# A change to a kernel

A Trainium2 kernel in raw Bass. Each change is traced through the code before it is run; then its result is given, and at the end why.

## The inputs

The reference program's inputs, by name, type and shape:

~~~text
x: float32 [3327, 256]
adj: float32 [3327, 3327]
L0_gnn_W: float32 [256, 256]
L0_gnn_b: float32 [256]
L0_ffn_gate_w: float32 [256, 8]
L0_ffn_gate_b: float32 [8]
L0_ffn_w1: float32 [8, 256, 1024]
L0_ffn_b1: float32 [8, 1024]
L0_ffn_w2: float32 [8, 1024, 256]
L0_ffn_b2: float32 [8, 256]
L1_gnn_W: float32 [256, 256]
L1_gnn_b: float32 [256]
L1_ffn_ln1_g: float32 [256]
L1_ffn_ln1_b: float32 [256]
L1_ffn_ln2_g: float32 [256]
L1_ffn_ln2_b: float32 [256]
L1_ffn_wq: float32 [256, 256]
L1_ffn_bq: float32 [256]
L1_ffn_wk: float32 [256, 256]
L1_ffn_bk: float32 [256]
L1_ffn_wv: float32 [256, 256]
L1_ffn_bv: float32 [256]
L1_ffn_wo: float32 [256, 256]
L1_ffn_bo: float32 [256]
L1_ffn_router_w: float32 [256, 8]
L1_ffn_router_b: float32 [8]
L1_ffn_w1: float32 [8, 256, 1024]
L1_ffn_b1: float32 [8, 1024]
L1_ffn_w2: float32 [8, 1024, 256]
L1_ffn_b2: float32 [8, 256]
~~~

## The kernel

This version passes the check below. Parts that the changes do not touch are left out, as marked.

~~~python
import numpy as np
from contextlib import ExitStack
import concourse.bass as bass
from concourse import mybir
F32 = mybir.dt.float32
F32R = mybir.dt.float32r
BF16 = mybir.dt.bfloat16
I32 = mybir.dt.int32
ALU = mybir.AluOpType
ACT = mybir.ActivationFunctionType
AX = mybir.AxisListType
ds = bass.ds
TOKENS, D, HID, EXPERTS, HEADS = 3327, 256, 1024, 8, 8
P = 128
DK = D // HEADS
NT = -(-TOKENS // P)
NP = NT * P
KT = D // P
HT = HID // P
LAST = TOKENS - (NT - 1) * P
CHUNK = 256
NCH = NP // CHUNK
HALF = NT // 2
TOP_K = 2
CAPACITY = int(np.ceil(TOKENS * 1.6 / EXPERTS))
HG = HEADS // 4
ZERO_COLS = 4096
# ... lines 28 to 35 left out
def named(name):
    NAMES.append(name)
    return f"{name}_{len(NAMES)}"
class Count:
# ... lines 40 to 44 left out
    def settle(self, eng):
        eng.wait_ge(self.sem, self.value)
def constants(nc, m, t, s):
# ... lines 48 to 52 left out
    with nc.sbuf_tensor(named("adj_rows"), [P, 2, NP], F32) as adj_rows, \
            nc.sbuf_tensor(named("zeros"), [P, ZERO_COLS], F32) as zeros, \
            nc.sbuf_tensor(named("iota_i"), [P, 64], I32) as iota_i, \
# ... lines 56 to 94 left out
        def _(sp):
            sp.dma_start(m.x[:], t["x"]).then_inc(x_loaded, 16)
            with sp.Fori(0, NT // 2) as i:
                for k in range(2):
                    sp.wait_ge(rows_summed, i * 2 + k + 1)
                    sp.dma_start(adj_rows[:, k, :], t["adj"][ds(i * 2 * P + k * P, P), :]).then_inc(rows_loaded[k], 16)
            sp.wait_ge(x_loaded, 16)
        @block.vector
        def _(dve):
            dve.sem_inc(rows_summed, 2)
# ... lines 105 to 120 left out
def inverse_roots(nc, m, s):
    guard, rooted = s("guarded"), s("rooted")
    with nc.sbuf_tensor(named("deg_tmp"), [P, 4, NT], F32) as tmp, nc.Block() as block:
# ... lines 124 to 138 left out
def normalise(nc, m, s, src, dst):
    stats, rooted, applied = s("stats"), s("var_rooted"), s("applied")
    with nc.sbuf_tensor(named("bn_st"), [P, NT, 6], F32) as st, nc.sbuf_tensor(named("bn_mv"), [P, NT, 2], F32) as mv, \
            nc.sbuf_tensor(named("bn_rs"), [P, NT], F32) as rs, nc.sbuf_tensor(named("bn_nb"), [P, NT], F32) as nb, \
            nc.sbuf_tensor(named("bn_vr"), [P, NT], F32) as vr, \
            nc.Block() as block:
        @block.vector
        def _(dve):
# ... lines 147 to 155 left out
            dve.scalar_tensor_tensor(nb[:], mv[:, :, 0], -1.0, rs[:], ALU.mult, ALU.mult).then_inc(applied, 1)
# ... lines 157 to 170 left out
def transposed_products(nc, m, s, src, products, take_act, take_dve, n_psum, affine=None, tail_sp=None):
    turned, copied, multiplied = s("turned"), s("copied"), s("multiplied")
    act_took, dve_took = s("act_took"), s("dve_took")
    with nc.sbuf_tensor(named("xt"), [P, 2, KT, P], F32) as xt, nc.psum_tensor(named("ps_turn"), [P, 2, 512], F32) as ps_turn, \
            nc.psum_tensor(named("ps_prod"), [P, 2, n_psum, 512], F32) as ps, nc.Block() as block:
        @block.tensor
        def _(pe):
            def turn(k):
                if k >= 2:
                    pe.wait_ge(copied, k - 1)
                for j in range(KT):
                    last = pe.transpose(ps_turn[:, k % 2, j * P:(j + 1) * P], src[:, k, j * P:(j + 1) * P], m.ident[:])
                last.then_inc(turned, 1)
# ... lines 184 to 195 left out
        def _(act):
            def copy(k):
# ... lines 198 to 200 left out
                for j in range(KT):
                    if affine:
                        last = act.activation(xt[:, k % 2, j, :], ps_turn[:, k % 2, j * P:(j + 1) * P], ACT.Identity,
                                              bias=affine[1][:, j:j + 1], scale=affine[0][:, j:j + 1])
                if not affine:
                    last = act.activation(xt[:, k % 2].rearrange("p j n -> p (j n)"), ps_turn[:, k % 2, 0:D], ACT.Copy)
                last.then_inc(copied, 1)
# ... lines 208 to 224 left out
def graph_layer(nc, m, t, s, w, dis, bias, relu):
    with nc.sbuf_tensor(named("y_hi"), [P, NT, D], F32R) as y_hi, nc.sbuf_tensor(named("y_lo"), [P, NT, D], F32R) as y_lo:
        def products(pe, xt, ps):
            for j in range(KT):
                last = pe.matmul(ps[:, 0, 0:D], xt[:, j, :], w[:, j, :], start=j == 0, stop=j == KT - 1)
            return last
        def take_act(act, k, ps, took):
            act.activation(y_hi[:, k, :], ps[:, 0, 0:D], ACT.Copy, scale=dis[:, k:k + 1]).then_inc(took, 1)
        def take_dve(dve, k, ps, act_took, took):
            dve.wait_ge(act_took, k + 1)
            dve.scalar_tensor_tensor(y_lo[:, k, :], ps[:, 0, 0:D], dis[:, k:k + 1], y_hi[:, k, :].bitcast(F32),
                                     ALU.mult, ALU.subtract).then_inc(took, 1)
        transposed_products(nc, m, s, m.xhat, products, take_act, take_dve, 1)
        loaded = [s("adj_loaded0"), s("adj_loaded1")]
        hi_made, lo_made, used = s("hi_made"), s("lo_made"), s("halves_used")
        summed, taken, chain = s("chunk_summed"), s("chunk_taken"), s("taking")
        with nc.sbuf_tensor(named("adj_raw"), [P, 2, HALF * CHUNK], F32) as raw, \
                nc.sbuf_tensor(named("adj_hi"), [P, 2, HALF, CHUNK], F32R) as hi, \
                nc.sbuf_tensor(named("adj_lo"), [P, 2, HALF, CHUNK], F32R) as lo, \
                nc.sbuf_tensor(named("gnn_tmp"), [P, 2, D], F32) as tmp, \
                nc.psum_tensor(named("ps_gnn"), [P, 2, 512], F32) as ps, nc.Block() as block:
            @block.sync
            def _(sp):
                with sp.Fori(0, NCH) as c:
                    for k in range(2):
                        sp.wait_ge(lo_made, c * 2 + k + 1)
                        sp.dma_start(raw[:, k, :], t["adjT"][ds(c, 1), k].rearrange("a p n -> p (a n)")).then_inc(loaded[k], 16)
            @block.scalar
            def _(act):
                def split_hi(c, k):
                    act.wait_ge(loaded[k], c * 16 + 16)
                    if k == 0:
                        act.wait_ge(used, c + 1)
                    else:
                        act.wait_ge(summed, c * 2 + 2)
# ... lines 260 to 263 left out
                act.wait_ge(hi_made, 2 * NCH)
            @block.tensor
            def _(pe):
                pe.sem_inc(used, 1)
                pe.sem_inc(summed, 2)
                with pe.Fori(0, NCH) as c:
                    for k in range(2):
                        pe.wait_ge(hi_made, c * 2 + k + 1)
                        pe.wait_ge(lo_made, c * 2 + k + 3)
                        for i in range(2):
                            if k == 0:
                                pe.wait_ge(taken, c * 2 + i + 1)
                            for j in range(HALF):
                                rows = slice(i * P, (i + 1) * P)
# ... lines 278 to 281 left out
                                last = pe.matmul(out, lo[:, k, j, rows], y_hi[:, n, :], start=False, stop=n == NT - 1)
                            if k == 1:
                                last.then_inc(summed, 1)
                        if k == 0:
                            last.then_inc(used, 1)
            @block.vector
            def _(dve):
                dve.sem_inc(lo_made, 2)
                dve.sem_inc(taken, 2)
# ... lines 291 to 294 left out
                def take(c):
                    for i in range(2):
                        xs = m.x[:, ds(c * 2 + i, 1), :].rearrange("p a d -> p (a d)")
                        dve.wait_ge(summed, c * 2 + i + 3)
                        dve.scalar_tensor_tensor(tmp[:, i, :], ps[:, i, 0:D], dis[:, ds(c * 2 + i, 1)], bias,
                                                 ALU.mult, ALU.add).then_inc(taken, 1)
                        dve.wait_ge(taken, c * 2 + i + 3)
                        if relu:
                            dve.scalar_tensor_tensor(xs, tmp[:, i, :], 0.0, xs, ALU.max, ALU.add).then_inc(chain, 1)
                        else:
                            dve.tensor_tensor(xs, tmp[:, i, :], xs, ALU.add).then_inc(chain, 1)
# ... lines 306 to 313 left out
def mixture_routes(nc, m, s, bias, top, capacity, chunks, slot_sets, weights):
    c_act, c_dve, c_pe = s("route_exp"), s("route_dve"), s("route_sums")
    with ExitStack() as ctx:
        def sb(name, shape, dt=F32):
            return ctx.enter_context(nc.sbuf_tensor(named("rt_" + name), shape, dt))
        hots = [sb(f"choice{k}", [P, NT, EXPERTS]) for k in range(top)]
        prob, key, mask = sb("prob", [P, NT, EXPERTS]), sb("key", [P, NT, EXPERTS]), sb("mask", [P, NT, EXPERTS])
        rank, best, total = sb("rank", [P, NT, EXPERTS]), sb("best", [P, NT]), sb("total", [P, NT])
# ... lines 322 to 327 left out
        ps = ctx.enter_context(nc.psum_tensor(named("ps_rank"), [P, 2, 512], F32))
# ... lines 329 to 336 left out
        def _(dve):
# ... lines 338 to 356 left out
            for k in range(top):
# ... lines 358 to 360 left out
                if k + 1 < top:
                    do(dve.scalar_tensor_tensor(prob[:], hots[k][:], -4.0, prob[:], ALU.mult, ALU.add))
            def ranks():
                mask_at.append(c.value)
                dve.wait_ge(c_pe, len(mask_at))
                do(dve.memset(carry[:, 0, :], 0.0))
                for k in range(NT):
                    do(dve.tensor_tensor(carry[:, k + 1, :], carry[:, k, :],
                                         ps[:, 1, k * EXPERTS:(k + 1) * EXPERTS], ALU.add))
                do(dve.tensor_tensor(rank[:], carry[:, 0:NT, :],
                                     ps[:, 0, 0:W].rearrange("p (t e) -> p t e", e=EXPERTS), ALU.add))
            do(dve.tensor_tensor(mask[:], hots[0][:], hots[1][:], ALU.add))
            do(dve.tensor_tensor(mask[:], mask[:], over_experts(m.real[:]), ALU.mult))
            ranks()
            if capacity is not None:
                do(dve.scalar_tensor_tensor(key[:], rank[:], float(capacity), mask[:], ALU.is_lt, ALU.mult))
                do(dve.tensor_tensor(key[:], key[:], by_expert(up), ALU.mult))
                do(dve.tensor_reduce(best[:], key[:], AX.X, ALU.max))
                do(dve.tensor_scalar(weights[0][:], best[:], 0.0, None, ALU.is_gt))
                do(dve.tensor_tensor(mask[:], key[:], over_experts(best[:]), ALU.is_equal))
                do(dve.tensor_tensor(mask[:], mask[:], over_experts(weights[0][:]), ALU.mult))
# ... lines 382 to 385 left out
            do(dve.tensor_tensor(steps[:], carry[:, NT, :].rearrange("p (e a) -> p e a", a=1).broadcast_to([P, EXPERTS, NCH]),
                                 m.multiples[:].rearrange("p (a n) -> p a n", a=1).broadcast_to([P, EXPERTS, NCH]), ALU.is_gt))
            do(dve.tensor_reduce(full[:], steps[:], AX.X, ALU.add))
            do(dve.memset(ends[:, 0:1], 0.0))
            for e in range(EXPERTS):
                do(dve.tensor_tensor(ends[:, e + 1:e + 2], ends[:, e:e + 1], full[:, e:e + 1], ALU.add))
            do(dve.tensor_tensor(owner[:], ends[:, 1:].rearrange("p (a e) -> p a e", a=1).broadcast_to([P, chunks, EXPERTS]),
                                 m.iota[:, 0:chunks].rearrange("p (n a) -> p n a", a=1).broadcast_to([P, chunks, EXPERTS]), ALU.is_le))
            do(dve.tensor_reduce(owner_f[:], owner[:], AX.X, ALU.add))
            do(dve.tensor_scalar(m.owner[:, 0:chunks], owner_f[:], float(EXPERTS - 1), None, ALU.min))
            do(dve.tensor_scalar(base[:], ends[:, 0:EXPERTS], float(CHUNK), None, ALU.mult))
            do(dve.tensor_tensor(rank[:], rank[:], by_expert(base[:]), ALU.add))
            do(dve.tensor_scalar(fine[:], ok[:], -1.0, 1.0, ALU.mult, ALU.add))
            for n, (hot, (put, get)) in enumerate(zip(rows_of, slot_sets)):
                do(dve.tensor_tensor(key[:], hot[:], rank[:], ALU.mult))
                do(dve.tensor_reduce(best[:], key[:], AX.X, ALU.add))
                do(dve.scalar_tensor_tensor(total[:], m.token_f[:], float(chunks * CHUNK + n * NP), best[:],
                                            ALU.add, ALU.subtract))
                do(dve.tensor_tensor(total[:], total[:], fine[:], ALU.mult))
                do(dve.tensor_tensor(put[:], total[:], best[:], ALU.add))
                do(dve.tensor_scalar(get[:], best[:], float(chunks * CHUNK - 1), None, ALU.min))
        @block.scalar
        def _(act):
            act.wait_ge(c_dve, 3)
            act.activation(prob[:], key[:], ACT.Exp).then_inc(c_act, 1)
        @block.tensor
        def _(pe):
            for r in range(rounds):
# ... lines 414 to 416 left out
                pe.matmul(ps[:, 1, 0:W], m.ones[:], flat, start=True, stop=True).then_inc(c_pe, 1)
def mixture_scatter(nc, m, s, rows, slots, puts):
    sent = s("rows_sent")
    with nc.Block() as block:
        @block.gpsimd
        def _(pool):
            for put in puts:
                for k in range(NT):
                    pool.indirect_dma_start(out=slots, out_offset=bass.IndirectOffsetOnAxis(put[:, k:k + 1], 0),
                                            in_=rows[:, k, :], in_offset=None).then_inc(sent, 16)
            pool.wait_ge(sent, 16 * NT * len(puts))
def expert_layers(nc, m, t, s, layer, chunks, slots, results):
# ... lines 429 to 433 left out
    TT = CHUNK // P
    with ExitStack() as ctx:
        def sb(name, shape, dt=F32):
            return ctx.enter_context(nc.sbuf_tensor(named("ex_" + name), shape, dt))
        w1, w2 = sb("w1", [P, 2, KT * HID]), sb("w2", [P, 2, HT * D])
        b1, b2 = sb("b1", [P, 2, HT]), sb("b2", [P, 2, D])
        rows, rows_t = sb("rows", [P, 2, TT, D]), sb("rows_t", [P, KT, CHUNK])
        hid, res = sb("hid", [P, HT, CHUNK]), sb("res", [P, 2, TT, D])
        ps_t = ctx.enter_context(nc.psum_tensor(named("ps_ex_t"), [P, KT, 512], F32))
        ps_h = ctx.enter_context(nc.psum_tensor(named("ps_ex_h"), [P, 4, 512], F32))
        ps_o = ctx.enter_context(nc.psum_tensor(named("ps_ex_o"), [P, TT, 512], F32))
        block = ctx.enter_context(nc.Block())
        @block.sync
        def _(sp):
            with sp.Fori(0, chunks // 2) as i:
                for k in range(2):
                    n = i * 2 + k
                    sp.wait_ge(out_made, n + 1)
                    e = sp.value_load(m.owner[0:1, ds(n, 1)], min_val=0, max_val=EXPERTS - 1)
                    sp.dma_start(rows[:, k], slots[ds(i * 2 * CHUNK + k * CHUNK, CHUNK), :].rearrange("(a p) d -> p a d", p=P)).then_inc(loaded[k], 16)
                    sp.dma_start(w1[:, k, :], w1_d[ds(e, 1)].rearrange("a p n -> (a p) n")).then_inc(loaded[k], 16)
                    sp.dma_start(b1[:, k, :], b1_d[ds(e, 1)].rearrange("a p n -> (a p) n")).then_inc(loaded[k], 16)
                    sp.dma_start(b2[:, k, :], b2_d[ds(e, 1)].rearrange("a p n -> (a p) n")).then_inc(loaded[k], 16)
                    sp.dma_start(w2[:, k, :], w2_d[ds(e, 1)].rearrange("a p n -> (a p) n")).then_inc(loaded[k], 16)
        @block.tensor
        def _(pe):
            with pe.Fori(0, chunks // 2) as i:
                for k in range(2):
# ... lines 462 to 464 left out
                    for a in range(TT):
                        for j in range(KT):
                            last = pe.transpose(ps_t[:, j, a * P:(a + 1) * P], rows[:, k, a, j * P:(j + 1) * P], m.ident[:])
                    last.then_inc(turned, 1)
                    pe.wait_ge(copied, n + 2)
                    for h in range(HT):
                        pe.wait_ge(hidden, n * HT + h + 1)
                        for j in range(KT):
                            last = pe.matmul(ps_h[:, h % 4, 0:CHUNK], w1[:, k, j * HID + h * P:j * HID + (h + 1) * P],
                                             rows_t[:, j, :], start=j == 0, stop=j == KT - 1)
                        last.then_inc(hidden_ps, 1)
                    pe.wait_ge(out_made, n + 2)
                    pe.wait_ge(hidden, n * HT + HT + 4)
                    for a in range(TT):
                        for h in range(HT):
                            last = pe.matmul(ps_o[:, a, 0:D], hid[:, h, a * P:(a + 1) * P],
                                             w2[:, k, h * D:(h + 1) * D], start=h == 0, stop=h == HT - 1)
                    last.then_inc(out_ps, 1)
        @block.scalar
        def _(act):
            act.sem_inc(copied, 1)
            act.sem_inc(hidden, 4)
            with act.Fori(0, chunks // 2) as i:
                for k in range(2):
                    n = i * 2 + k
                    act.wait_ge(turned, n + 1)
                    act.activation(rows_t[:], ps_t[:, :, 0:CHUNK], ACT.Copy).then_inc(copied, 1)
                    act.wait_ge(out_ps, n + 1)
                    for h in range(HT):
                        act.wait_ge(hidden_ps, n * HT + h + 1)
                        act.activation(hid[:, h, :], ps_h[:, h % 4, 0:CHUNK], ACT.Gelu, bias=b1[:, k, h:h + 1]).then_inc(hidden, 1)
        @block.vector
        def _(dve):
            dve.sem_inc(out_ps, 1)
            dve.sem_inc(out_made, 2)
            with dve.Fori(0, chunks // 2) as i:
                for k in range(2):
# ... lines 502 to 504 left out
                    dve.tensor_tensor(res[:, k], ps_o[:, :, 0:D], b2[:, k, :].rearrange("p (a d) -> p a d", a=1).broadcast_to([P, TT, D]),
                                      ALU.add).then_inc(out_made, 1)
            dve.wait_ge(out_made, chunks + 2)
        @block.gpsimd
        def _(pool):
            pool.sem_inc(res_free, 2)
            with pool.Fori(0, chunks // 2) as i:
                for k in range(2):
                    n = i * 2 + k
                    pool.wait_ge(out_made, n + 3)
                    pool.dma_start(results[ds(i * 2 * CHUNK + k * CHUNK, CHUNK), :].rearrange("(a p) d -> p a d", p=P),
                                   res[:, k]).then_inc(stored[k], 16)
                    pool.wait_ge(stored[k], i * 16 + 16)
                    pool.sem_inc(res_free, 1)
def mixture_gather(nc, m, s, results, gets, weights, x):
    RING = 4
    come = [s(f"row_come{k}") for k in range(RING)]
    added = s("row_added")
    with nc.sbuf_tensor(named("got"), [P, RING, D], F32) as got, nc.Block() as block:
        jobs = [(k, c) for k in range(NT) for c in range(len(gets))]
        @block.gpsimd
        def _(pool):
            for n, (k, c) in enumerate(jobs):
                if n >= RING:
                    pool.wait_ge(added, n - RING + 1)
                pool.indirect_dma_start(out=got[:, n % RING, :], out_offset=None, in_=results,
                                        in_offset=bass.IndirectOffsetOnAxis(gets[c][:, k:k + 1], 0)).then_inc(come[n % RING], 16)
        @block.vector
        def _(dve):
            for n, (k, c) in enumerate(jobs):
                dve.wait_ge(come[n % RING], 16 * (n // RING) + 16)
                if n:
                    dve.wait_ge(added, n)
                dve.scalar_tensor_tensor(x[:, k, :], got[:, n % RING, :], weights[c][:, k:k + 1], x[:, k, :],
                                         ALU.mult, ALU.add).then_inc(added, 1)
            dve.wait_ge(added, len(jobs))
def gate_logits(nc, m, s, src, w):
    def products(pe, xt, ps):
        for j in range(KT):
            last = pe.matmul(ps[:, 0, 0:EXPERTS], xt[:, j, :], w[:, j, :], start=j == 0, stop=j == KT - 1)
        return last
    def take_act(act, k, ps, took):
        act.activation(m.logits[:, k, :], ps[:, 0, 0:EXPERTS], ACT.Copy).then_inc(took, 1)
    def take_dve(dve, k, ps, act_took, took):
        dve.sem_inc(took, 1)
    transposed_products(nc, m, s, src, products, take_act, take_dve, 1)
def mixture(nc, m, t, s, layer, src, gate, bias, capacity, chunks, slots, results, x):
    n_rows = TOP_K if capacity is None else 1
    with ExitStack() as ctx:
        def sb(name, shape, dt=F32):
            return ctx.enter_context(nc.sbuf_tensor(f"mx{layer}_" + name, shape, dt))
        slot_sets = [(sb(f"put{c}", [P, NT], I32), sb(f"get{c}", [P, NT], I32)) for c in range(n_rows)]
        weights = [sb(f"weight{c}", [P, NT]) for c in range(n_rows)]
        gate_logits(nc, m, s, src, gate)
        mixture_routes(nc, m, s, bias, TOP_K, capacity, chunks, slot_sets, weights)
        mixture_scatter(nc, m, s, src, slots, [put for put, _ in slot_sets])
        expert_layers(nc, m, t, s, layer, chunks, slots, results)
        mixture_gather(nc, m, s, results, [get for _, get in slot_sets], weights, x)
def add_rows(nc, m, s, row):
    done = s("row_added_all")
    with nc.Block() as block:
        @block.vector
        def _(dve):
            dve.tensor_tensor(m.x[:], m.x[:], m.rows[:, row:row + 1, :].broadcast_to([P, NT, D]), ALU.add).then_inc(done, 1)
            dve.wait_ge(done, 1)
def keep_x(nc, m, s):
    stored = s("x_stored")
    with nc.Block() as block:
        @block.sync
        def _(sp):
            sp.dma_start(m.x_kept, m.x[:].rearrange("p t d -> p (t d)")).then_inc(stored, 16)
            sp.wait_ge(stored, 16)
def project(nc, m, t, s):
    loaded, kept = s("qkv_loaded"), [s("qk_kept0"), s("qk_kept1")]
    G = 2 * HG
    with nc.sbuf_tensor(named("wqk"), [P, 2, KT, D], F32) as wqk, nc.sbuf_tensor(named("wv"), [P, KT, D], F32) as wv, \
            nc.sbuf_tensor(named("qk_hi"), [P, 2, G, P], F32R) as hi, nc.sbuf_tensor(named("qk_lo"), [P, 2, G, P], F32R) as lo:
        with nc.Block() as block:
            @block.sync
            def _(sp):
                sp.dma_start(wqk[:, 0], t["wq"]).then_inc(loaded, 16)
                sp.dma_start(wqk[:, 1], t["wk"]).then_inc(loaded, 16)
                sp.dma_start(wv[:], t["wv"]).then_inc(loaded, 16)
                sp.wait_ge(loaded, 48)
        def products(pe, xt, ps):
            for g in range(G):
                for j in range(KT):
                    pe.matmul(ps[:, 0, g * P:(g + 1) * P], wqk[:, g // HG, j, g % HG * P:(g % HG + 1) * P], xt[:, j, :],
                              start=j == 0, stop=j == KT - 1)
            for j in range(KT):
                last = pe.matmul(ps[:, 1, 0:D], xt[:, j, :], wv[:, j, :], start=j == 0, stop=j == KT - 1)
            return last
        def take_act(act, k, ps, took):
            if k >= 2:
                act.wait_ge(kept[k % 2], k // 2 * 32)
            for g in range(G):
                last = act.activation(hi[:, k % 2, g, :], ps[:, 0, g * P:(g + 1) * P], ACT.Identity,
                                      bias=m.cols[:, 4 + g:5 + g])
            last.then_inc(took, 1)
        def take_dve(dve, k, ps, act_took, took):
            dve.tensor_tensor(m.xhat[:, k, :], ps[:, 1, 0:D], m.rows[:, 4, :], ALU.add)
            dve.wait_ge(act_took, k + 1)
            for g in range(G):
                last = dve.scalar_tensor_tensor(lo[:, k % 2, g, :], ps[:, 0, g * P:(g + 1) * P], m.cols[:, 4 + g:5 + g],
                                                hi[:, k % 2, g, :].bitcast(F32), ALU.add, ALU.subtract)
            last.then_inc(took, 1)
        def store(sp, act_took, dve_took):
            for k in range(NT):
                sp.wait_ge(act_took, k + 1)
                sp.wait_ge(dve_took, k + 1)
                for n, part in enumerate((hi, lo)):
                    sp.dma_start(m.qk[n, :, :, k * P:(k + 1) * P].rearrange("g p n -> p g n"),
                                 part[:, k % 2].bitcast(F32)).then_inc(kept[k % 2], 16)
            for k in range(2):
                sp.wait_ge(kept[k], 16 * NT)
        transposed_products(nc, m, s, m.xhat, products, take_act, take_dve, 2,
                            affine=(m.cols[:, 0:2], m.cols[:, 2:4]), tail_sp=store)
# ... lines 622 to 659 stand in the diff
            def load_queries(hg, b, par):
                sp.wait_ge(scored, hg * NCH * NT + 2 * NT if isinstance(b, int) else b * NT + (hg * NCH + 1) * NT)
                for r, part in enumerate((0, 1, 0)):
                    sp.dma_start(qst[r * DK:(r + 1) * DK, par, :, :].bitcast(F32),
                                 m.qk[part, hg, :, ds(b * CHUNK, CHUNK)].rearrange("(h p) n -> p h n", p=DK)).then_inc(q_loaded[par], 16)
            for hg in range(HG):
                load_queries(hg, 0, 0)
# ... lines 667 to 699 stand in the diff
                if k == 0:
                    pe.wait_ge(rows_made, g + 1)
                for h in range(FOUR):
# ... lines 703 to 730 stand in the diff
                    elif par == 0:
# ... lines 732 to 805 stand in the diff
    keep_x(nc, m, s)
    normalise(nc, m, s, m.x, m.x)
    normalise(nc, m, s, m.x, m.xhat)
    project(nc, m, t, s)
    add_rows(nc, m, s, 5)
    attend(nc, m, t, s)
def second_mixture(nc, m, t, s):
    normalise(nc, m, s, m.x, m.xhat)
    scaled, loaded = s("ln2_scaled"), s("x_back")
    with nc.sbuf_tensor(named("x_back"), [P, NT, D], F32) as back, nc.Block() as block:
        @block.sync
        def _(sp):
            sp.dma_start(back[:].rearrange("p t d -> p (t d)"), m.x_kept).then_inc(loaded, 16)
        @block.vector
        def _(dve):
            dve.tensor_tensor(m.xhat[:], m.xhat[:], m.rows[:, 2:3, :].broadcast_to([P, NT, D]), ALU.mult).then_inc(scaled, 1)
            dve.wait_ge(scaled, 1)
            dve.tensor_tensor(m.xhat[:], m.xhat[:], m.rows[:, 3:4, :].broadcast_to([P, NT, D]), ALU.add).then_inc(scaled, 1)
            dve.wait_ge(loaded, 16)
            dve.tensor_tensor(m.x[:], m.x[:], back[:], ALU.add).then_inc(scaled, 1)
            dve.wait_ge(scaled, 3)
    mixture(nc, m, t, s, 1, m.xhat, m.router, m.bias8[:, 1, :], CAPACITY, MOE1_CHUNKS, m.slots1, m.results1, m.x)
class Memory:
    def __init__(self, nc, ctx):
        def sb(name, shape, dt=F32):
            return ctx.enter_context(nc.sbuf_tensor("k_" + name, shape, dt))
        def dram(name, shape):
            return nc.dram_tensor(name, shape, F32).ap()
        self.x, self.xhat = sb("x", [P, NT, D]), sb("xhat", [P, NT, D])
        self.ident, self.ident_b = sb("ident", [P, P]), sb("ident_b", [P, P], BF16)
        self.ones, self.before = sb("ones", [P, P]), sb("before", [P, P])
        self.real, self.token, self.token_f = sb("real", [P, NT]), sb("token", [P, NT], I32), sb("token_f", [P, NT])
        self.iota, self.falling = sb("iota", [P, 64]), sb("falling", [P, EXPERTS])
        self.multiples = sb("multiples", [P, NCH])
        self.deg, self.dis0, self.dis1 = sb("deg", [P, NT]), sb("dis0", [P, NT]), sb("dis1", [P, NT])
        self.wg0, self.wg1 = sb("wg0", [P, KT, D]), sb("wg1", [P, KT, D])
        self.gate, self.router = sb("gate", [P, KT, EXPERTS]), sb("router", [P, KT, EXPERTS])
        self.rows, self.cols = sb("rows", [P, N_ROWS, D]), sb("cols", [P, N_COLS])
        self.bias8, self.logits = sb("bias8", [P, 2, EXPERTS]), sb("logits", [P, NT, EXPERTS])
        self.owner = sb("owner", [P, 64], I32)
        self.slots0 = dram("slots0", [MOE0_CHUNKS * CHUNK + TOP_K * NP, D])
        self.slots1 = dram("slots1", [MOE1_CHUNKS * CHUNK + NP, D])
        self.results0, self.results1 = dram("results0", [MOE0_CHUNKS * CHUNK, D]), dram("results1", [MOE1_CHUNKS * CHUNK, D])
        self.x_kept, self.qk = dram("x_kept", [P, NT * D]), dram("qk_parts", [2, 2 * HG, P, NP])
def program(nc, t, out, phases="gnn0 moe0 gnn1 att moe1"):
    NAMES.clear()
    with ExitStack() as ctx:
        used = [0]
        def stage():
            stack = ExitStack()
            def sem(name):
                used[0] += 1
                return stack.enter_context(nc.semaphore(f"{name}_{used[0]}"))
            return stack, sem
        m = Memory(nc, ctx)
        stack, s = stage()
        with stack:
            constants(nc, m, t, s)
        stack, s = stage()
        with stack:
            inverse_roots(nc, m, s)
        if "gnn0" in phases:
            stack, s = stage()
            with stack:
                normalise(nc, m, s, m.x, m.xhat)
                graph_layer(nc, m, t, s, m.wg0, m.dis0, m.rows[:, 0, :], False)
        if "moe0" in phases:
            stack, s = stage()
            with stack:
                normalise(nc, m, s, m.x, m.xhat)
                mixture(nc, m, t, s, 0, m.xhat, m.gate, m.bias8[:, 0, :], None, MOE0_CHUNKS, m.slots0, m.results0, m.x)
        if "gnn1" in phases:
            stack, s = stage()
            with stack:
                normalise(nc, m, s, m.x, m.xhat)
                graph_layer(nc, m, t, s, m.wg1, m.dis1, m.rows[:, 1, :], True)
        if "att" in phases:
            stack, s = stage()
            with stack:
                attention(nc, m, t, s)
# ... lines 886 to 897 left out
def host_layout(inputs):
    g = {k: np.asarray(v) for k, v in inputs.items()}
    x = np.zeros((NP, D), np.float32)
    x[:TOKENS] = g["x"]
    adj = np.zeros((NP, NP), np.float32)
    adj[:TOKENS, :TOKENS] = g["adj"]
    a = {"x": x.reshape(NT, P, D).transpose(1, 0, 2), "adj": adj,
         "adjT": adj.reshape(NCH, CHUNK, 2, HALF, P).transpose(0, 2, 4, 3, 1).reshape(NCH, 2, P, HALF * CHUNK)}
# ... lines 906 to 911 left out
    rows = ("L0_gnn_b", "L1_gnn_b", "L1_ffn_ln2_g", "L1_ffn_ln2_b", "L1_ffn_bv", "L1_ffn_bo")
    a["rows"] = np.broadcast_to(np.stack([g[n] for n in rows]), (P, N_ROWS, D))
# ... lines 914 to 922 left out
def kernel(**inputs):
# ... lines 924 to 927 left out
    t = {n: nc.dram_tensor(n, a.shape, F32, kind="ExternalInput").ap() for n, a in arrays.items()}
    out = nc.dram_tensor("out", (P, NT, D), F32, kind="ExternalOutput").ap()
    program(nc, t, out)
    r = run_bass_kernel_spmd(nc, [arrays], core_ids=[0])
    return r.results[0]["out"].transpose(1, 0, 2).reshape(NP, D)[:TOKENS]
~~~

## The check

Each version is built for the chip and then run in the instruction-level simulator with its race detector on. The run must end, and the outputs must be finite and agree with the reference within bounds. A version can fail by a data race, a semaphore race, a deadlock, NaN or inf, wrong values, a read of memory that it has not written, or a refusal by the build. The simulator fills memory that was never written with NaN and refuses most reads of bytes that still belong to an earlier tile. The race detector takes semaphore waits and drains, with what follows from them, as order. Queue order serves between TensorE's matmuls and transposes, except in the row-tile case below; on another engine it does not order a compute instruction's write after an earlier compute instruction's read, whatever the distance. It also counts as data races, when nothing orders them, two engines on one PSUM bank and 32-partition quadrant, reads included; two matmuls from different row tiles of one tiling mode into one bank and quadrant; and two Pool instructions in which different Q7 cores both read or both write the same 16 partitions, the cores being counted from each operand's start partition. A wait on an engine's compute instruction covers its earlier compute instructions. Most reads of SBUF or PSUM bytes last written under another tensor's name are refused, padding included.

## Change 1, to the kernel above

~~~diff
--- before.py
+++ after.py
@@ -622,38 +622,58 @@
 KEYS = 512
 STACK = 3 * DK
 FOUR = 4
+RING = 4
+POOL_TILES = [k for k in range(NT - 4) if k % 3 != 2]
+DVE_TILES = [k for k in range(NT - 8) if k % 3 == 2]
+def up_to(tiles, k):
+    return sum(x <= k for x in tiles) if k >= 0 else -sum(x > NT + k for x in tiles)
 def attend(nc, m, t, s):
     KC = -(-NP // KEYS)
     QT = CHUNK // P
     N_MAX = QT * FOUR * KC
-    N_USES = N_MAX + 2 + QT
-    PER_HG = (N_MAX + 2) + (NCH - 1) * N_USES + QT
+    WO_AT = 8
+    ahead = [("max", c) for c in range(N_MAX)] + [("row", half) for half in range(2)]
+    finish = [("out", a) for a in range(QT)]
+    def uses(b, has_next):
+        last = finish if not (isinstance(b, int) and b <= 0) else []
+        return ahead[:WO_AT] + last + ahead[WO_AT:] if has_next else last
+    N_USES = len(ahead) + len(finish)
+    PER_HG = len(ahead) * NCH + len(finish) * NCH
     scale = float(DK) ** -0.5
-    k_loaded, q_loaded, wo_loaded = s("k_loaded"), [s("q_loaded0"), s("q_loaded1")], s("wo_loaded")
+    k_loaded = [s(f"k_loaded{h}") for h in range(FOUR)]
+    q_loaded, wo_loaded = [s("q_loaded0"), s("q_loaded1")], s("wo_loaded")
     ones_row = s("ones_row")
     scored, exped, used = s("scored"), s("exped"), s("probs_used")
     x_made, x_free, max_made, rows_made, context = s("x_made"), s("x_free"), s("max_made"), s("rows_made"), s("context")
+    pool_added, dve_added, summed = s("pool_added"), s("dve_added"), s("summed")
     with ExitStack() as ctx:
         def sb(name, shape, dt=F32):
-            return ctx.enter_context(nc.sbuf_tensor("at_" + name, shape, dt))
+            return ctx.enter_context(nc.sbuf_tensor(named("at_" + name), shape, dt))
         def pb(name, shape):
             return ctx.enter_context(nc.psum_tensor("ps_" + name, shape, F32))
         kst, qst = sb("kst", [STACK + 1, FOUR, NP], F32R), sb("qst", [STACK + 1, 2, FOUR, CHUNK], F32R)
-        probs, wo = sb("probs", [P, 2, FOUR, CHUNK]), sb("wo", [P, HG, D])
+        probs, wo = sb("probs", [P, RING, FOUR, CHUNK]), sb("wo", [P, HG, D])
+        pool_sum, dve_sum = sb("pool_sum", [P, 2, FOUR, CHUNK]), sb("dve_sum", [P, 2, FOUR, CHUNK])
         part_max, maxima = sb("part_max", [P, QT * FOUR, KC]), sb("maxima", [P, QT * FOUR], BF16)
         rden, cx = sb("rden", [P, CHUNK]), sb("cx", [P, CHUNK])
-        ps_s, ps_o, ps_z = pb("s", [P, 2, FOUR, CHUNK]), pb("o", [P, 512]), pb("z", [P, 512])
+        ps_s, ps_o, ps_z = pb("s", [P, 2, FOUR, CHUNK]), pb("o", [P, 2, CHUNK]), pb("z", [P, 2, CHUNK])
         ps_x = pb("x", [P, 2, 512])
         block = ctx.enter_context(nc.Block())
         def blocks(eng, one):
             for hg in range(HG):
                 one(hg, -1, 1, True)
-                with eng.Fori(0, NCH // 2) as i:
-                    one(hg, i * 2, 0, True)
+                one(hg, 0, 0, True)
+                with eng.Fori(0, (NCH - 3) // 2) as i:
                     one(hg, i * 2 + 1, 1, True)
+                    one(hg, i * 2 + 2, 0, True)
+                one(hg, NCH - 2, 1, True)
                 one(hg, NCH - 1, 0, False)
         def uses_before(hg, b):
-            return b * N_USES + (hg * PER_HG + N_MAX + 2)
+            if isinstance(b, int) and b <= 0:
+                return hg * PER_HG + (len(ahead) if b == 0 else 0)
+            return b * N_USES + (hg * PER_HG + 2 * len(ahead) - N_USES)
+        def slot(par, k):
+            return (par * NT + k) % RING
         @block.sync
         def _(sp):
             sp.dma_start(wo[:], t["wo"]).then_inc(wo_loaded, 16)
@@ -667,33 +687,62 @@
                 for h in range(FOUR):
                     for r, part in enumerate((0, 0, 1)):
                         sp.dma_start(kst[r * DK:(r + 1) * DK, h, :].bitcast(F32),
-                                     m.qk[part, HG + hg, h * DK:(h + 1) * DK, :]).then_inc(k_loaded, 16)
+                                     m.qk[part, HG + hg, h * DK:(h + 1) * DK, :]).then_inc(k_loaded[h], 16)
                 with sp.Fori(0, NCH // 2) as i:
                     load_queries(hg, i * 2 + 1, 1)
                     load_queries(hg, i * 2 + 2, 0)
+        def sum_tiles(eng, hg, b, par, k, tiles, total, added):
+            g = b + hg * NCH
+            n = tiles.index(k)
+            if n == 0:
+                return
+            eng.wait_ge(exped, g * NT + (k + 3))
+            if n == 1:
+                eng.wait_ge(summed, g + 1)
+                eng.tensor_tensor(total[:, par], probs[:, slot(par, tiles[0])], probs[:, slot(par, k)], ALU.add)\
+                   .then_inc(added, 2)
+            else:
+                eng.wait_ge(added, g * len(tiles) + (n + RING))
+                eng.tensor_tensor(total[:, par], total[:, par], probs[:, slot(par, k)], ALU.add).then_inc(added, 1)
         @block.gpsimd
         def _(pool):
             pool.memset(kst[STACK:STACK + 1].bitcast(F32), 1.0).then_inc(ones_row, 1)
+            pool.sem_inc(pool_added, RING)
+            def one(hg, b, par, has_next):
+                if isinstance(b, int) and b < 0:
+                    return
+                for k in POOL_TILES:
+                    sum_tiles(pool, hg, b, par, k, POOL_TILES, pool_sum, pool_added)
+            blocks(pool, one)
         @block.tensor
         def _(pe):
             pe.sem_inc(scored, 2 * NT)
-            pe.sem_inc(used, 2)
-            def maxima_step(hg, b, par, c, u0):
-                qt, h, kc = c // (FOUR * KC), c // KC % FOUR, c % KC
-                n = min(KEYS, NP - kc * KEYS)
-                pe.wait_ge(x_free, u0 + (c + 1))
-                pe.matmul(ps_x[:, c % 2, 0:n], qst[0:STACK, par, h, qt * P:(qt + 1) * P],
-                          kst[0:STACK, h, kc * KEYS:kc * KEYS + n], start=True, stop=True).then_inc(x_made, 1)
-            def maxima_rows(hg, b, u0):
-                pe.wait_ge(max_made, b + (hg * NCH + 2))
-                for half in range(2):
-                    pe.wait_ge(x_free, u0 + (N_MAX + half + 1))
+            pe.sem_inc(used, RING)
+            pe.sem_inc(summed, 2)
+            def use_x(hg, b, par, kind, c, u):
+                if kind == "max":
+                    h, qt, kc = c // (QT * KC), c // KC % QT, c % KC
+                    n = min(KEYS, NP - kc * KEYS)
+                    if isinstance(b, int) and b < 0 and qt == 0 and kc == 0:
+                        pe.wait_ge(k_loaded[h], (hg + 1) * 48)
+                    pe.wait_ge(x_free, u + 1)
+                    pe.matmul(ps_x[:, c % 2, 0:n], qst[0:STACK, 1 - par, h, qt * P:(qt + 1) * P],
+                              kst[0:STACK, h, kc * KEYS:kc * KEYS + n], start=True, stop=True).then_inc(x_made, 1)
+                elif kind == "row":
+                    if c == 0:
+                        pe.wait_ge(max_made, b + (hg * NCH + 2))
+                    pe.wait_ge(x_free, u + 1)
                     for hh in range(2):
                         for qt in range(QT):
-                            col = qt * FOUR + half * 2 + hh
-                            last = pe.matmul(ps_x[STACK:STACK + 1, half, hh * CHUNK + qt * P:hh * CHUNK + (qt + 1) * P],
+                            col = (c * 2 + hh) * QT + qt
+                            last = pe.matmul(ps_x[STACK:STACK + 1, c, hh * CHUNK + qt * P:hh * CHUNK + (qt + 1) * P],
                                              maxima[:, col:col + 1], m.ident_b[:], start=True, stop=True)
                     last.then_inc(x_made, 1)
+                else:
+                    if c == 0:
+                        pe.wait_ge(context, (b + hg * NCH) * 2)
+                    pe.wait_ge(x_free, u + 1)
+                    pe.matmul(ps_x[:, c, 0:D], cx[:, c * P:(c + 1) * P], wo[:, hg, :], start=True, stop=True).then_inc(x_made, 1)
             def scores(hg, b, par, k):
                 g = b + hg * NCH
                 pe.wait_ge(exped, g * NT + (k + 1))
@@ -703,28 +752,29 @@
                     last = pe.matmul(ps_s[:, k % 2, h, :], kst[:, h, k * P:(k + 1) * P], qst[:, par, h, :],
                                      start=True, stop=True)
                 last.then_inc(scored, 1)
-            def values(hg, b, k):
+            def sums(par, source, rows, start, stop):
+                for h in range(FOUR):
+                    last = pe.matmul(ps_z[h * DK:(h + 1) * DK, par, :], m.ones[0:rows, 0:DK],
+                                     source[0:rows, h, :], start=start, stop=stop)
+                return last
+            direct = [k for k in range(NT) if k not in POOL_TILES and k not in DVE_TILES]
+            def values(hg, b, par, k):
                 g = b + hg * NCH
                 pe.wait_ge(exped, g * NT + (k + 3))
-                if k == 0:
-                    pe.wait_ge(context, g * 2 + 1)
                 rows = LAST if k == NT - 1 else P
                 for h in range(FOUR):
                     lanes = slice(h * DK, (h + 1) * DK)
-                    pe.matmul(ps_o[lanes, 0:CHUNK], m.xhat[0:rows, k, (hg * FOUR + h) * DK:(hg * FOUR + h + 1) * DK],
-                              probs[0:rows, k % 2, h, :], start=k == 0, stop=k == NT - 1)
-                for h in range(FOUR):
-                    last = pe.matmul(ps_z[h * DK:(h + 1) * DK, 0:CHUNK], m.ones[0:rows, 0:DK],
-                                     probs[0:rows, k % 2, h, :], start=k == 0, stop=k == NT - 1)
+                    last = pe.matmul(ps_o[lanes, par, :], m.xhat[0:rows, k, (hg * FOUR + h) * DK:(hg * FOUR + h + 1) * DK],
+                                     probs[0:rows, slot(par, k), h, :], start=k == 0, stop=k == NT - 1)
+                if k in direct:
+                    last = sums(par, probs[:, slot(par, k)], rows, k == direct[0], False)
                 last.then_inc(used, 1)
             def one(hg, b, par, has_next):
                 first = isinstance(b, int) and b < 0
-                u0 = hg * PER_HG if first else uses_before(hg, b)
-                if first:
-                    pe.wait_ge(k_loaded, (hg + 1) * 16 * 3 * FOUR)
-                    if hg == 0:
-                        pe.wait_ge(ones_row, 1)
-                        pe.wait_ge(wo_loaded, 16)
+                todo = [(kind, c, uses_before(hg, b) + n) for n, (kind, c) in enumerate(uses(b, has_next))]
+                if first and hg == 0:
+                    pe.wait_ge(ones_row, 1)
+                    pe.wait_ge(wo_loaded, 16)
                 if has_next:
                     if first:
                         pe.wait_ge(q_loaded[0], 48 * (hg * (NCH // 2 + 1) + 1))
@@ -732,74 +782,95 @@
                         pe.wait_ge(q_loaded[1], b * 24 + 48 * (hg * (NCH // 2) + 1))
                     else:
                         pe.wait_ge(q_loaded[0], b * 24 + (24 + 48 * (hg * (NCH // 2 + 1) + 1)))
+                if first:
+                    for kind, c, u in todo:
+                        use_x(hg, b, par, kind, c, u)
+                    return
+                g = b + hg * NCH
                 done = 0
                 for k in range(NT):
-                    if not first:
-                        scores(hg, b, par, k)
-                    if has_next:
-                        upto = -(-N_MAX * (k + 1) // (NT - 3)) if not first else N_MAX
-                        while done < min(upto, N_MAX):
-                            maxima_step(hg, b, 1 - par, done, u0)
-                            done += 1
-                        if k == (NT - 2 if not first else 0):
-                            maxima_rows(hg, b, u0)
-                    if first:
-                        return
+                    scores(hg, b, par, k)
+                    upto = len(todo) * (k + 1) // (NT - 2) if k < NT - 2 else len(todo)
+                    if k < NT - 3:
+                        upto = min(upto, len(todo) - 2)
+                    while done < upto:
+                        use_x(hg, b, par, *todo[done])
+                        done += 1
                     if k:
-                        values(hg, b, k - 1)
-                values(hg, b, NT - 1)
-                pe.wait_ge(context, (b + hg * NCH) * 2 + 3)
-                for a in range(QT):
-                    u = (N_MAX + 2 if has_next else 0) + a
-                    pe.wait_ge(x_free, u0 + (u + 1))
-                    pe.matmul(ps_x[:, a, 0:D], cx[:, a * P:(a + 1) * P], wo[:, hg, :], start=True, stop=True).then_inc(x_made, 1)
+                        values(hg, b, par, k - 1)
+                values(hg, b, par, NT - 1)
+                pe.wait_ge(dve_added, g * len(DVE_TILES) + (len(DVE_TILES) + RING))
+                sums(par, dve_sum[:, par], P, False, False)
+                pe.wait_ge(pool_added, g * len(POOL_TILES) + (len(POOL_TILES) + RING))
+                sums(par, pool_sum[:, par], P, False, True).then_inc(summed, 1)
+                if not has_next:
+                    for n in range(QT):
+                        use_x(hg, b + 1, par, "out", n, (hg + 1) * PER_HG - QT + n)
             blocks(pe, one)
         @block.scalar
         def _(act):
             act.sem_inc(exped, 2)
             def one(hg, b, par, has_next):
                 if isinstance(b, int) and b < 0:
+                    if hg:
+                        act.wait_ge(used, hg * NCH * NT + RING)
+                        act.wait_ge(pool_added, hg * NCH * len(POOL_TILES) + RING)
+                        act.wait_ge(dve_added, hg * NCH * len(DVE_TILES) + RING)
                     return
                 g = b + hg * NCH
                 for k in range(NT):
                     act.wait_ge(scored, g * NT + (k + 1 + 2 * NT))
                     act.wait_ge(used, g * NT + (k + 1))
-                    act.activation(probs[:, k % 2], ps_s[:, k % 2], ACT.Exp, scale=scale).then_inc(exped, 1)
+                    act.wait_ge(pool_added, g * len(POOL_TILES) + (up_to(POOL_TILES, k - RING) + RING))
+                    act.wait_ge(dve_added, g * len(DVE_TILES) + (up_to(DVE_TILES, k - RING) + RING))
+                    act.activation(probs[:, slot(par, k)], ps_s[:, k % 2], ACT.Exp, scale=scale).then_inc(exped, 1)
             blocks(act, one)
         @block.vector
         def _(dve):
             dve.sem_inc(x_free, 2)
-            dve.sem_inc(context, 1)
+            dve.sem_inc(dve_added, RING)
+            def divide(hg, b, par):
+                g = b + hg * NCH
+                dve.wait_ge(summed, g + 3)
+                dve.reciprocal(rden[:], ps_z[:, par, :]).then_inc(context, 1)
+                dve.wait_ge(context, g * 2 + 1)
+                dve.tensor_tensor(cx[:], ps_o[:, par, :], rden[:], ALU.mult).then_inc(context, 1)
+            def read_x(hg, b, par, kind, c, u):
+                dve.wait_ge(x_made, u + 1)
+                if kind == "max":
+                    kc = c % KC
+                    dve.tensor_reduce(part_max[:, c // KC, kc:kc + 1], ps_x[:, c % 2, 0:min(KEYS, TOKENS - kc * KEYS)],
+                                      AX.X, ALU.max).then_inc(x_free, 1)
+                    if c == N_MAX - 1:
+                        dve.wait_ge(x_free, u + 3)
+                        dve.tensor_reduce(maxima[:], part_max[:], AX.X, ALU.max).then_inc(max_made, 1)
+                elif kind == "row":
+                    dve.tensor_scalar(qst[STACK:STACK + 1, 1 - par, c * 2:c * 2 + 2, :].rearrange("p h n -> p (h n)"),
+                                      ps_x[STACK:STACK + 1, c, :], -1.0, None, ALU.mult).then_inc(x_free, 1)
+                    if c == 1:
+                        dve.wait_ge(x_free, u + 3)
+                        dve.sem_inc(rows_made, 1)
+                else:
+                    xs = m.x[:, ds(b * QT + (c - QT), 1), :].rearrange("p a d -> p (a d)")
+                    dve.tensor_tensor(xs, ps_x[:, c, 0:D], xs, ALU.add).then_inc(x_free, 1)
             def one(hg, b, par, has_next):
                 first = isinstance(b, int) and b < 0
-                u0 = hg * PER_HG if first else uses_before(hg, b)
-                if has_next:
-                    for c in range(N_MAX):
-                        kc = c % KC
-                        n = min(KEYS, TOKENS - kc * KEYS)
-                        dve.wait_ge(x_made, u0 + (c + 1))
-                        dve.tensor_reduce(part_max[:, c // KC, kc:kc + 1], ps_x[:, c % 2, 0:n], AX.X, ALU.max)\
-                           .then_inc(x_free, 1)
-                    dve.wait_ge(x_free, u0 + (N_MAX + 2))
-                    dve.tensor_reduce(maxima[:], part_max[:], AX.X, ALU.max).then_inc(max_made, 1)
-                    for half in range(2):
-                        dve.wait_ge(x_made, u0 + (N_MAX + half + 1))
-                        dve.tensor_scalar(qst[STACK:STACK + 1, 1 - par, half * 2:half * 2 + 2, :].rearrange("p h n -> p (h n)"),
-                                          ps_x[STACK:STACK + 1, half, :], -1.0, None, ALU.mult).then_inc(x_free, 1)
-                    dve.wait_ge(x_free, u0 + (N_MAX + 4))
-                    dve.sem_inc(rows_made, 1)
-                if first:
-                    return
-                g = b + hg * NCH
-                dve.wait_ge(used, g * NT + (NT + 2))
-                dve.reciprocal(rden[:], ps_z[:, 0:CHUNK]).then_inc(context, 1)
-                dve.wait_ge(context, g * 2 + 2)
-                dve.tensor_tensor(cx[:], ps_o[:, 0:CHUNK], rden[:], ALU.mult).then_inc(context, 1)
-                for a in range(QT):
-                    u = (N_MAX + 2 if has_next else 0) + a
-                    xs = m.x[:, ds(b * QT + a, 1), :].rearrange("p a d -> p (a d)")
-                    dve.wait_ge(x_made, u0 + (u + 1))
-                    dve.tensor_tensor(xs, ps_x[:, a, 0:D], xs, ALU.add).then_inc(x_free, 1)
+                todo = [(kind, c, uses_before(hg, b) + n) for n, (kind, c) in enumerate(uses(b, has_next))]
+                if not first and not (isinstance(b, int) and b == 0):
+                    divide(hg, b - 1, 1 - par)
+                at = {}
+                for n, k in enumerate(DVE_TILES):
+                    at.setdefault(min(len(todo), len(todo) * (k + 2) // (NT - 2)), []).append(k)
+                for n in range(len(todo) + 1):
+                    if not first:
+                        for k in at.get(n, []):
+                            sum_tiles(dve, hg, b, par, k, DVE_TILES, dve_sum, dve_added)
+                    if n < len(todo):
+                        read_x(hg, b, par, *todo[n])
+                if not has_next:
+                    divide(hg, b, par)
+                    for n in range(QT):
+                        read_x(hg, b + 1, par, "out", n, (hg + 1) * PER_HG - QT + n)
             blocks(dve, one)
             dve.wait_ge(x_free, HG * PER_HG + 2)
 def attention(nc, m, t, s):
~~~

### Trace

**Step 1. The diff in order.**
- Constants: `RING = 4`, `POOL_TILES`, `DVE_TILES`, `up_to`. `uses` defines the order of ps_x uses. `k_loaded` becomes four semaphores; `pool_added`, `dve_added`, `summed` are new.
- Buffers: `probs` has 4 slots; `pool_sum` and `dve_sum` are new. `ps_o` and `ps_z` become `[P, 2, CHUNK]`, indexed by `par`.
- `blocks` peels block 0 and block NCH-2; `uses_before` and `slot` are new arithmetic.
- sync: per-head `k_loaded`. Pool: adds exp tiles.
- PE: `use_x` replaces the maxima functions; `values` loses its `context` wait; partial sums go into ps_z by `sums`.
- ACT: ring waits. DVE: `divide` moves to the start of the next block, `sum_tiles` is interleaved with `read_x`.

**Step 2. Numbers.** NT=26, NCH=13, KC=7, QT=2, N_MAX=56, `ahead` has 58 entries, N_USES=60. PER_HG = 58·13+2·13 = 780. Uses by block: 58 (b=-1), 58 (b=0), 60 each for b=1..11, 2 for b=12, 2 at the end: 116+660+4 = 780. `uses_before` gives 58 for b=0, 116 for b=1, 776 for b=12, and the tail starts at 778. The counts agree. The bank alternates: eight maxima, out 0, out 1, then maximum 8. Use u waits for `x_free >= u+1`, which with the initial 2 means use u-2 was read.

**Step 3. Shapes and columns of the maxima.** Now c = h·14+qt·7+kc, so `part_max[:, c // KC]` is h·QT+qt, and the row step reads `col = (c * 2 + hh) * QT + qt`. These match. DVE reads 255 columns of the last piece, and the matmul writes 256. The row write to `qst[96, 1-par]` follows `x_made`, which covers the scores of block b-1.

**Step 4. Loads.** In b=-1 the head h runs 0..3, and each waits `k_loaded[h] >= (hg+1)*48`, the three DMAs of that head. Query waits: b=0 needs q_loaded[1] 48, b=1 needs q_loaded[0] 96, b=11 needs 336 = 7·48. Each matches its load.

**Step 5. Pool legality.** `memset` on `kst[96:97]` uses core 0 on partitions that core 6 writes in `tensor_tensor`. Is there an order? PE waits `ones_row`, then scores, ACT then exps, and Pool waits `exped`. That chain orders them. The operands are SBUF only.

**Step 6. Sums.** POOL_TILES are k<22 with k%3≠2; DVE_TILES are 2,5,8,11,14,17; `direct` is 20,22,23,24,25. The second tile increments by 2, so n=2 waits 6 with the initial 4: met. Reuse of `total[:, par]` waits `summed >= g+1`, meaning block g-2 is folded in. ps_z starts at tile 20 and ends with the pool sums; each group is alone in its bank and quadrant while open.

**Step 7. Sharing the banks of ps_o and ps_z.** `ps_o [P, 2, CHUNK]` is 2·256·4 = 2048 bytes: both parities lie in one bank. `divide(hg, b - 1, 1 - par)` on DVE reads one half while PE in block b writes the other. The Trainium skill's PSUM page states that two engines on one bank and quadrant collide even at disjoint columns. The former `pe.wait_ge(context, g * 2 + 1)` at k=0 is removed, so what orders `values(b, par, 0)` after the divide?

For b=1..11: at k=0 `upto` = 60·1//24 = 2, at k=1 it is 5. Use 2 waits for the read of use 0, and DVE performs that after `divide`. `values(…, 0)` comes after use 2 in the k=1 step. The order holds through `x_free`.

**Step 8. The same question for b=12.** `has_next` is False, so `todo` has the 2 outs. For k<23 the line `upto = min(upto, len(todo) - 2)` gives 0. At k=1 PE issues scores(0), scores(1) and then `values(12, 0, 0)`. Its waits are `rows_made` (set by DVE in block 11, before the divide) and `exped` for tile 0. ACT for tile 0 waits scored, used, pool_added and `dve_added >= g*6+4`; the last covers block 11's tile sums, which DVE finishes before `divide(11)`. Nothing reaches past the divide.

So PE writes `ps_o[lanes, 0, :]` while DVE's `tensor_tensor(cx[:], ps_o[:, 1, :], …)` is unordered with it, on all four quadrants. The first order appears only at exp 6, whose `dve_added` wait needs DVE's tile 5. Values 0..5 stay exposed. On a clock the divide probably finishes earlier, but distance does not make an order.

**Step 9. The rest of block 12.** DVE places tiles at `2*(k+2)//24`: tiles 2,5,8 at 0; tiles 11,14,17 at 1. Tile 11 therefore comes after `read_x` of out 0, which waits for `x_made`. PE issues out 0 only at k=23. ACT's exp 15 needs `up_to(DVE_TILES, 11)` = 4, so g·6+8, but after tile 8 the count is g·6+7. ACT stops at exp 15, PE stops at `values(15)` in the k=16 step, and DVE waits on out 0. This is a cycle on every schedule.

In blocks 0..11 the same placement is harmless: tile k waits for uses up to about 2.5(k+2), which PE issues by step k+1, while exp k+4 is the one that needs tile k, except tile 5, which exp 6 already needs.

**Step 10. Remaining places.** cx and rden reuse is covered by the `x_made` wait of the outs, since PE waited `context`. Context values: 2g+1 after the reciprocal, 2g+2 after the product, and out waits 2g for block g-1: consistent. m.x index for the tail is 26+c-2 = 24+c: right. PSUM is 4+1+1+2 = 8 banks. SBUF growth is about 24 KiB; the full total cannot be formed from the printed lines.

**Step 11. Weighing.** Two faults stand, both in block 12. The unordered bank sharing between `values(12, 0)` and `divide(11)` is present in the waits on every schedule, and it is met at the k=1 step. The cycle closes only at exp 15, later in the same block. If the detector judges by order as described, it should report the PSUM bank first; otherwise the run stops in the deadlock. The forecast is a data race, with the hang close behind.

Verdict before the run: it fails with a data race (chance of passing: 2 in 100).

### Result

The version failed with a data race.

~~~text
PsumBankConflict: PSUM bank conflict (core 0): DVE READ(ps_o) and the earlier PE WRITE(ps_o) both use PSUM bank 4, partitions 0-31, and nothing orders them: the earlier instruction is PE instruction #9601 and engine DVE is only synchronized with PE instructions through #9592.
Prior Instruction I-8065 :  PE Matmult wait:S[exped_96]>=315 out=[dt.float32@ps_o_set:[[512, 32], [1, 256]]] in=[dt.float32@at_probs_91_set:[[4096, 128], [1, 256]], dt.float32@k_xhat_set:[[6656, 128], [1, 32]]] start_tensor_calc=True stop_tensor_calc=False tile_size=(128, 32) tile_position=(0, 0) 
Current Instruction I-13865 : DVE TensorTensor wait:S[context_102]>=23 out=[dt.float32@at_cx_98_set:[[256, 128], [1, 256]]] in=[dt.float32@ps_o_set+256:[[512, 128], [1, 256]], dt.float32@at_rden_97_set:[[256, 128], [1, 256]]] op=AluOpType.mult  update:S[context_102]++1
~~~

## Trying a fix

Step 8 found it: `context` 23 is `divide` at g=11, `exped` 315 is `values` at g=12, k=0, on bank 4. PE needs a `context` wait of 2g before `values`. Step 9's cycle is mended too: the `len(todo) - 2` cap, meant for rows, holds back the outs of block 12.

~~~diff
--- before.py
+++ after.py
@@ -762,4 +762,6 @@
                 g = b + hg * NCH
                 pe.wait_ge(exped, g * NT + (k + 3))
+                if k == 0 and not (isinstance(b, int) and b == 0):
+                    pe.wait_ge(context, g * 2)
                 rows = LAST if k == NT - 1 else P
                 for h in range(FOUR):
@@ -792,5 +794,5 @@
                     scores(hg, b, par, k)
                     upto = len(todo) * (k + 1) // (NT - 2) if k < NT - 2 else len(todo)
-                    if k < NT - 3:
+                    if has_next and k < NT - 3:
                         upto = min(upto, len(todo) - 2)
                     while done < upto:
~~~

`context` reaches 2g with the product of block g-1, whose `summed` PE has already raised, so the new wait closes the bank conflict without a cycle. Block 0 needs none: the tail outs waited. In block 12 out 0 is now issued at k=11, so DVE reaches tile 11 before exp 15 needs it; tile 17 precedes out 1 at k=23. The risk is a fault in the second head group that the first stop hid. Chance of passing: 87 in 100.

The patched version passed the check.

The run confirms that the two edits together pass; neither was run alone, so the deadlock of step 9 stays an argument, and the patched version was not run on a chip. The `context` wait cures the fault. It gives up the overlap of `divide(11)` with the first `values` of block 12. The printed lines show no further place to mend.

## Why change 1 failed

The deciding rule, that two engines must not be on one PSUM bank and 32-partition quadrant unordered, whatever the columns, stands in the message and on the Trainium skill's PSUM page. Before the change, `pe.wait_ge(context, g * 2 + 1)` at k=0, with the initial 1, held each block's first `values` behind the previous block's product.

On a chip an actual overlap raises `PSUM_COLLISION` and spoils reads. Nothing prevents it; whether the timing meets is not run.

The trace in hindsight. Step 8 decided it, and its pair is the one that the run reported.

Step 7 covers blocks 1 to 11 and leaves block 0 of the second head group unargued; the tail outs' wait for `context` 26 closes that.

Step 9's deadlock recounts correctly: tile 8 leaves g·6+7, exp 15 needs g·6+8. The first run stopped earlier, so the deadlock was never seen. The patched version lacks it by the arithmetic: `if has_next and k < NT - 3` lets out 0 go at k=11 (2·12//24 = 1), before exp 15 is needed. SBUF space, open in step 10, did not stop the build.

To carry over. When a PSUM tile is double-buffered and its reader moves into the next block, check whether the two halves share a bank. If they do, and both accesses touch the same 32-partition quadrant, trace what orders reader and writer in every block, including a peeled last block whose work list is shorter.
